# Cross-engine ordering on the shared projection/state PSUM bank, and spacer instructions after waits in the Vector and Pool streams of a hand-synchronised retention + FP4 FFN layer

A Trainium2 kernel in raw Bass, reviewed for correctness before it was run.

## The reference

~~~python
import numpy as np
import jax
import jax.numpy as jnp
def _softmax(x, axis=-1):
    return jax.nn.softmax(x, axis=axis)
def _gelu(x):
    return jax.nn.gelu(x, approximate=True)
def _silu(x):
    return jax.nn.silu(x)
def _sigmoid(x):
    return jax.nn.sigmoid(x)
def _layernorm(x, axis=-1, eps=1e-05):
    m = jnp.mean(x, axis=axis, keepdims=True)
    v = jnp.var(x, axis=axis, keepdims=True)
    return (x - m) / jnp.sqrt(v + eps)
def _scatter_add(tgt, idx, src, axis=0):
    return tgt.at[idx].add(src)
def _segment_sum(src, seg, n):
    return jax.ops.segment_sum(src, seg, n)
kernel_name = 'mk_seq_postln_d1_jaxref_r8_70216a'
def setup_inputs(seed: int=0):
    np.random.seed(seed)
    _w = jnp.asarray
    def _L0_attn_setup():
        import jax, jax.numpy as jnp
        import numpy as np
        H = 128
        NH = 8
        DQK = H // NH
        DV = 2 * H // NH
        VDIM = 2 * H
        B, L = (2, 256)
        EPS = 1e-05
        ROPE_BASE = 10000.0
        def rope(x):
            b, t, h, d = x.shape
            inv_freq = 1.0 / ROPE_BASE ** (jnp.arange(0, d, 2, dtype=jnp.float32) / d)
            ang = jnp.arange(t, dtype=jnp.float32)[:, None] * inv_freq[None, :]
            cos = jnp.cos(ang)[None, :, None, :]
            sin = jnp.sin(ang)[None, :, None, :]
            xp = x.reshape(b, t, h, d // 2, 2)
            x0, x1 = (xp[..., 0], xp[..., 1])
            out = jnp.stack([x0 * cos - x1 * sin, x1 * cos + x0 * sin], axis=-1)
            return out.reshape(b, t, h, d).astype(x.dtype)
        key = jax.random.key(seed)
        ks = jax.random.split(key, 6)
        def w(k, shape):
            lim = 2 ** (-2.5) * np.sqrt(6.0 / (shape[0] + shape[1]))
            return jax.random.uniform(k, shape, jnp.float32, -lim, lim)
        return {'hidden_states': jax.random.normal(ks[0], (B, L, H), jnp.float32), 'Wq': w(ks[1], (H, H)), 'Wk': w(ks[2], (H, H)), 'Wv': w(ks[3], (H, VDIM)), 'Wg': w(ks[4], (H, VDIM)), 'Wo': w(ks[5], (VDIM, H)), 'g_norm_w': jnp.ones((DV,), jnp.float32)}
    _L0_attn_in = _L0_attn_setup()
    def _L0_ffn_setup():
        import jax, jax.numpy as jnp
        import numpy as np
        BLOCK = 16
        _GRID = jnp.array([0.0, 0.5, 1.0, 1.5, 2.0, 3.0, 4.0, 6.0], dtype=jnp.float32)
        _MID = jnp.array([0.25, 0.75, 1.25, 1.75, 2.5, 3.5, 5.0], dtype=jnp.float32)
        def fp4_quant_dequant(x):
            shape = x.shape
            xb = x.reshape(shape[:-1] + (shape[-1] // BLOCK, BLOCK))
            scale = jnp.max(jnp.abs(xb), axis=-1, keepdims=True) / 6.0
            scale = jnp.maximum(scale, jnp.float32(1e-12))
            xn = xb / scale
            idx = jnp.searchsorted(_MID, jnp.abs(xn))
            q = _GRID[idx] * jnp.sign(xn) * scale
            return q.reshape(shape)
        def fp4_linear(x, w):
            xq = fp4_quant_dequant(x)
            wq = fp4_quant_dequant(w)
            return jnp.einsum('bsk,nk->bsn', xq, wq)
        key = jax.random.key(seed)
        k1, k2, k3, k4 = jax.random.split(key, 4)
        H, I = (128, 352)
        x = jax.random.normal(k1, (4, 512, H), dtype=jnp.float32)
        w_gate = jax.random.normal(k2, (I, H), dtype=jnp.float32) * 0.02
        w_up = jax.random.normal(k3, (I, H), dtype=jnp.float32) * 0.02
        w_down = jax.random.normal(k4, (H, I), dtype=jnp.float32) * 0.02
        return {'x': x, 'w_gate': w_gate, 'w_up': w_up, 'w_down': w_down}
    _L0_ffn_in = _L0_ffn_setup()
    _d = {'L0_attn_hidden_states': _L0_attn_in['hidden_states'], 'L0_attn_Wq': _L0_attn_in['Wq'], 'L0_attn_Wk': _L0_attn_in['Wk'], 'L0_attn_Wv': _L0_attn_in['Wv'], 'L0_attn_Wg': _L0_attn_in['Wg'], 'L0_attn_Wo': _L0_attn_in['Wo'], 'L0_attn_g_norm_w': _L0_attn_in['g_norm_w'], 'L0_ffn_w_gate': _L0_ffn_in['w_gate'], 'L0_ffn_w_up': _L0_ffn_in['w_up'], 'L0_ffn_w_down': _L0_ffn_in['w_down']}
    _x0 = _d['L0_attn_hidden_states']
    _d['L0_attn_hidden_states'] = jax.random.normal(jax.random.fold_in(jax.random.key(seed), 1), (1, 2048, 128), dtype=_x0.dtype)
    del _x0
    return _d
def reference(L0_attn_hidden_states, L0_attn_Wq, L0_attn_Wk, L0_attn_Wv, L0_attn_Wg, L0_attn_Wo, L0_attn_g_norm_w, L0_ffn_w_gate, L0_ffn_w_up, L0_ffn_w_down):
    def _L0_attn_ref(hidden_states, Wq, Wk, Wv, Wg, Wo, g_norm_w):
        import jax, jax.numpy as jnp
        import numpy as np
        H = 128
        NH = 8
        DQK = H // NH
        DV = 2 * H // NH
        VDIM = 2 * H
        B, L = (2, 256)
        EPS = 1e-05
        ROPE_BASE = 10000.0
        def rope(x):
            b, t, h, d = x.shape
            inv_freq = 1.0 / ROPE_BASE ** (jnp.arange(0, d, 2, dtype=jnp.float32) / d)
            ang = jnp.arange(t, dtype=jnp.float32)[:, None] * inv_freq[None, :]
            cos = jnp.cos(ang)[None, :, None, :]
            sin = jnp.sin(ang)[None, :, None, :]
            xp = x.reshape(b, t, h, d // 2, 2)
            x0, x1 = (xp[..., 0], xp[..., 1])
            out = jnp.stack([x0 * cos - x1 * sin, x1 * cos + x0 * sin], axis=-1)
            return out.reshape(b, t, h, d).astype(x.dtype)
        b, l, _ = hidden_states.shape
        q = (hidden_states @ Wq).reshape(b, l, NH, DQK)
        k = (hidden_states @ Wk).reshape(b, l, NH, DQK)
        v = (hidden_states @ Wv).reshape(b, l, NH, DV)
        q = rope(q)
        k = rope(k)
        q = jnp.transpose(q, (0, 2, 1, 3)).astype(jnp.float32)
        k = jnp.transpose(k, (0, 2, 1, 3)).astype(jnp.float32)
        v = jnp.transpose(v, (0, 2, 1, 3)).astype(jnp.float32)
        s = jnp.log2(1.0 - jnp.exp2(-5.0 - jnp.arange(NH, dtype=jnp.float32)))
        pos = jnp.arange(l, dtype=jnp.float32)
        diff = pos[:, None] - pos[None, :]
        decay = jnp.where(diff >= 0, jnp.exp2(diff[None] * s[:, None, None]), 0.0)
        scores = jnp.einsum('bhqd,bhkd,hqk->bhqk', q * DQK ** (-0.5), k, decay)
        o = jnp.einsum('bhqk,bhkd->bhqd', scores, v)
        o = jnp.transpose(o, (0, 2, 1, 3))
        o = o * jax.lax.rsqrt(jnp.mean(o * o, axis=-1, keepdims=True) + EPS) * g_norm_w
        g = hidden_states @ Wg
        o = o.reshape(b, l, VDIM) * (g * jax.nn.sigmoid(g))
        return o @ Wo
    def _L0_ffn_ref(x, w_gate, w_up, w_down):
        import jax, jax.numpy as jnp
        import numpy as np
        BLOCK = 16
        _GRID = jnp.array([0.0, 0.5, 1.0, 1.5, 2.0, 3.0, 4.0, 6.0], dtype=jnp.float32)
        _MID = jnp.array([0.25, 0.75, 1.25, 1.75, 2.5, 3.5, 5.0], dtype=jnp.float32)
        def fp4_quant_dequant(x):
            shape = x.shape
            xb = x.reshape(shape[:-1] + (shape[-1] // BLOCK, BLOCK))
            scale = jnp.max(jnp.abs(xb), axis=-1, keepdims=True) / 6.0
            scale = jnp.maximum(scale, jnp.float32(1e-12))
            xn = xb / scale
            idx = jnp.searchsorted(_MID, jnp.abs(xn))
            q = _GRID[idx] * jnp.sign(xn) * scale
            return q.reshape(shape)
        def fp4_linear(x, w):
            xq = fp4_quant_dequant(x)
            wq = fp4_quant_dequant(w)
            return jnp.einsum('bsk,nk->bsn', xq, wq)
        gate = fp4_linear(x, w_gate)
        y = fp4_linear(x, w_up)
        h = jax.nn.silu(gate) * y
        return fp4_linear(h, w_down)
    x = L0_attn_hidden_states
    x = _layernorm(x + _L0_attn_ref(x, L0_attn_Wq, L0_attn_Wk, L0_attn_Wv, L0_attn_Wg, L0_attn_Wo, L0_attn_g_norm_w), axis=-1)
    x = _layernorm(x + _L0_ffn_ref(x, L0_ffn_w_gate, L0_ffn_w_up, L0_ffn_w_down), axis=-1)
    return x
_drawn_inputs = setup_inputs
def setup_inputs(seed=0):
    import zlib
    import numpy as np
    out = dict(_drawn_inputs(seed))
    spreads = {'L0_attn_g_norm_w': (1.0, 0.6)}
    factors = {'L0_attn_Wq': 3.717,
     'L0_attn_Wk': 3.721,
     'L0_attn_Wv': 3.682,
     'L0_attn_Wg': 3.733,
     'L0_attn_Wo': 3.717,
     'L0_ffn_w_gate': 5.551,
     'L0_ffn_w_up': 5.286,
     'L0_ffn_w_down': 5.298}
    for name, (base, spread) in spreads.items():
        noise = np.random.default_rng([zlib.crc32(name.encode()), seed]).standard_normal(out[name].shape)
        drawn = base * np.exp(spread * noise) if base else spread * noise
        out[name] = jnp.asarray(drawn.astype(out[name].dtype))
    for name, factor in factors.items():
        out[name] = (out[name] * factor).astype(out[name].dtype)
    return out
~~~

## The kernel before

This version failed with a data race:

~~~text
PsumBankConflict: PSUM bank conflict (core 0): Activation READ(ps) and the earlier PE WRITE(ps) both use PSUM bank 4, partitions 0-31, and nothing orders them: the earlier instruction is PE instruction #2 and engine Activation is only synchronized with PE instructions through #1. Two engines may not access one 2048-byte PSUM bank within the same 32-partition quadrant at the same time, reads included and whether or not their bytes overlap (here partitions 0-127 on PE and 0-127 on Activation): the bank is one single-ported RAM per partition and the hardware does not arbitrate. On trn2 the NEFF runs to completion and NRT reports TRAINIUM_NC_ERROR_TYPE_PSUM_COLLISION (NRT_EXEC_COMPLETED_WITH_ERR, code 1004), a colliding read can return corrupted data and a colliding Activation or DVE write is mostly dropped; measured for every pairing of a PE write, an Activation read or write and a DVE read or write in one block, clean across quadrants and across banks. Order the two with a semaphore wait, or put them on different banks. (neuron-cc's scheduler fences such pairs, in a pass concourse does not run; Tile serializes the accesses to each PSUM bank.)
Prior Instruction I-159 :  PE Matmult wait:S[d_x1]>=16 out=[dt.float32@ps_set+2304:[[4096, 128], [1, 128]]] in=[dt.float32@ident_set:[[128, 128], [1, 128]], dt.float32@x_in_set+128:[[256, 128], [1, 128]]] start_tensor_calc=True stop_tensor_calc=True is_transpose=True tile_size=(128, 128) tile_position=(0, 0)  update:S[xT_pe]++1
[cut]
~~~

~~~python
import numpy as np
import concourse.bass as bass
from concourse import mybir
from contextlib import ExitStack
T = 2048
H = 128
NH = 8
DQK = H // NH
VD = 2 * H
DV = VD // NH
I = 352
IP = 384
C = 128
NC = T // C
BLK = 16
XB = H // BLK
HB = I // BLK
EPS = 1e-5
WR = 88
WT = I // WR
MAGIC = 2.0 ** 22 * (1 + 2.0 ** -7)
NUDGE = 1.0 + 2.0 ** -22
ROPE = ["cos", "sin"]
ROPEADD = ["first", "second"]
QMASK = ["even", "odd"]
STATE = ["masked", "next"]
RMS = ["sum", "mean"]
RMSP = ["rstd", "gate"]
LN = ["sum", "stats", "aggr", "eps", "norm"]
QUANT = ["amax", "scale", "nudged", "inv", "ratio", "plus", "grid"]
def at(stage, step, c):
    return c * len(stage) + (stage.index(step) + 1)
def constants():
    f = np.float32
    inv = (1.0 / f(10000.0) ** (np.arange(0, DQK, 2, dtype=f) / f(DQK))).astype(f)
    ang = (np.arange(T, dtype=f)[:, None] * inv[None, :]).astype(f).astype(np.float64)
    lg = np.log1p(-np.exp2(-5.0 - np.arange(NH)))
    i = (np.arange(T) % C)[:, None]
    dec = np.stack([np.exp(i * lg) * DQK ** -0.5, np.exp(-i * lg)], 1)
    tab = np.empty((T, 2, 2, NH, DQK // 2))
    for n, fn in enumerate((np.cos, np.sin)):
        tab[:, n] = fn(ang)[:, None, None, :] * dec[:, :, :, None]
    row = np.arange(128)
    head = 2 * (row // 32) + (row % 16) // 8
    g = np.exp(C * lg[head])
    cst = np.zeros((128, VD + 3))
    cst[:, :VD] = (head[:, None] == np.arange(VD)[None, :] // DV) * g[:, None]
    cst[:, VD] = g
    cst[:, VD + 1] = head % 2 == 0
    cst[:, VD + 2] = head % 2 == 1
    return tab.reshape(T, 256).astype(f), cst.astype(f)
def seq_postln_kernel(nc, x, wq, wk, wv, wg, wo, gw, w_gate, w_up, w_down, tab, cst, out):
    f32, bf16 = mybir.dt.float32, mybir.dt.bfloat16
    ALU, ACT, AX = mybir.AluOpType, mybir.ActivationFunctionType, mybir.AxisListType
    with ExitStack() as ctx:
        def sb(name, *shape, dt=f32):
            return ctx.enter_context(nc.sbuf_tensor(name, list(shape), dt))
        def sem(name):
            return ctx.enter_context(nc.semaphore(name))
        w_nat = sb("w_nat", 128, 2, H)
        w_qk = sb("w_qk", 128, 256)
        w_vg = sb("w_vg", 128, 2, VD)
        wo_nat = sb("wo_nat", 128, 2, H)
        wo_s = sb("wo_s", 128, 2, H)
        gnw = sb("gnw", 128, 1)
        ident = sb("ident", 128, 128)
        causal = sb("causal", 128, 128)
        consts = sb("consts", 128, VD + 3)
        state_mask, decay, even, odd = (consts[:, :VD], consts[:, VD:VD + 1],
                                        consts[:, VD + 1:VD + 2], consts[:, VD + 2:VD + 3])
        minus_half = sb("minus_half", 128, NH)
        wgu_nat = sb("wgu_nat", WR, 2 * WT * H)
        wd_nat = sb("wd_nat", 128, I)
        wgu_q = sb("wgu_q", WR, 2 * WT * H)
        wd_q = sb("wd_q", 128, IP)
        wgu_T = sb("wgu_T", 128, 2, I)
        wd_T = sb("wd_T", 128, 3, H)
        wr_ratio = sb("wr_ratio", 128, 2 * WT * H)
        wr_magic = sb("wr_magic", 128, 2 * WT * H, dt=bf16)
        wr_plus = sb("wr_plus", 128, 2 * WT * H)
        wr_small = sb("wr_small", 128, 4, 64)
        x_in = sb("x_in", 128, 2, H)
        x_res = sb("x_res", 128, 2, H)
        tabs = sb("tabs", 128, 2, 256)
        xT = sb("xT", 128, 2, C)
        v_sb = sb("v_sb", 128, 2, VD)
        silu_g = sb("silu_g", 128, 2, VD)
        rope_c = sb("rope_c", 128, 2, 256)
        rope_s = sb("rope_s", 128, 2, 256)
        qk = sb("qk", 128, 2, 256)
        qkT = sb("qkT", 128, 2, 256)
        q_eo = sb("q_eo", 128, 2, 2, C)
        probs = sb("probs", 128, 2, NH, C)
        raw = sb("raw", 128, 2, 4, C)
        S = sb("S", 128, 2, VD)
        Um = sb("Um", 128, VD)
        o_sq = sb("o_sq", 128, 2, VD)
        ss = sb("ss", 128, 2, NH)
        ms = sb("ms", 128, 2, NH)
        rstd_h = sb("rstd_h", 128, 2, NH)
        gate_o = sb("gate_o", 128, 2, VD)
        y = sb("y", 128, 2, VD)
        yT = sb("yT", 128, 2, 2, C)
        r = [sb(f"r{n}", 128, 2, H) for n in (1, 2)]
        stats = [sb(f"stats{n}", 128, 2, 6) for n in (1, 2)]
        mv = [sb(f"mv{n}", 128, 2, 2) for n in (1, 2)]
        veps = [sb(f"veps{n}", 128, 2, 1) for n in (1, 2)]
        rstd = [sb(f"rstd{n}", 128, 2, 1) for n in (1, 2)]
        x1 = sb("x1", 128, 2, H)
        x2 = sb("x2", 128, 2, H)
        xs = sb("xs", 128, 2, 4, XB)
        x_ratio = sb("x_ratio", 128, H)
        x_magic = sb("x_magic", 128, H, dt=bf16)
        x_plus = sb("x_plus", 128, H)
        x_grid = sb("x_grid", 128, 2, H)
        xq = sb("xq", 128, 2, H)
        xqT = sb("xqT", 128, 2, C)
        silu_h = sb("silu_h", 128, 2, I)
        h = sb("h", 128, 2, I)
        hs = sb("hs", 128, 2, 4, HB)
        h_ratio = sb("h_ratio", 128, I)
        h_magic = sb("h_magic", 128, I, dt=bf16)
        h_plus = sb("h_plus", 128, I)
        h_grid = sb("h_grid", 128, 2, I)
        hq = sb("hq", 128, 2, IP)
        hT = sb("hT", 128, 2, 3, C)
        ps = ctx.enter_context(nc.psum_tensor("ps", [128, 8, 512], f32))
        sc_ps = ps[:, 0:4, 0:256]
        qkT_ps = ps[:, 0, 256:512]
        gate_ps = ps[:, 1, 0:I]
        up_ps = ps[:, 2, 0:I]
        xqT_ps = ps[:, 3, 256:384]
        qk_ps = ps[:, 4, 0:256]
        xT_ps = ps[:, 4, 256:384]
        U_ps = ps[:, 4, 256:512]
        o_ps = ps[:, 5, 0:VD]
        yT_ps = ps[:, 6, 0:256]
        att_ps = ps[:, 6, 256:384]
        hT_ps = ps[:, 6, 0:384]
        down_ps = ps[:, 6, 384:512]
        vg_ps = ps[:, 7, :]
        d_x, d_tab, d_res, d_out = ([sem(f"{n}{p}") for p in range(2)] for n in ("d_x", "d_tab", "d_res", "d_out"))
        d_w1, d_w2, d_w3, d_cst = sem("d_w1"), sem("d_w2"), sem("d_w3"), sem("d_cst")
        c_pool, c_ident, c_wqk, c_wo, c_zero = (sem("c_pool"), sem("c_ident"), sem("c_wqk"), sem("c_wo"),
                                                sem("c_zero"))
        wquant_v, wmagic_a, wq_done, wT_pe, wT_act = (sem("wquant_v"), sem("wmagic_a"), sem("wq_done"),
                                                      sem("wT_pe"), sem("wT_act"))
        hmagic_a, xmagic_a = sem("hmagic_a"), sem("xmagic_a")
        xT_pe, proj_pe, qkT_pe, sc_pe, o_pe, U_pe = (sem("xT_pe"), sem("proj_pe"), sem("qkT_pe"),
                                                     sem("sc_pe"), sem("o_pe"), sem("U_pe"))
        yT_pe, att_pe, xqT_pe, gu_pe, hT_pe, down_pe = (sem("yT_pe"), sem("att_pe"), sem("xqT_pe"),
                                                        sem("gu_pe"), sem("hT_pe"), sem("down_pe"))
        xT_act, vg_act, qkT_act, raw_act, sq_act, yT_act, xqT_act, silu_act, hT_act = (
            sem("xT_act"), sem("vg_act"), sem("qkT_act"), sem("raw_act"), sem("sq_act"), sem("yT_act"),
            sem("xqT_act"), sem("silu_act"), sem("hT_act"))
        rope_v, probs_v, state_v, rms_v, y_v, ln1_v, ln2_v, h_v, xquant_v, hquant_v = (
            sem("rope_v"), sem("probs_v"), sem("state_v"), sem("rms_v"), sem("y_v"), sem("ln1_v"),
            sem("ln2_v"), sem("h_v"), sem("xquant_v"), sem("hquant_v"))
        rope_p, qmask_p, probs_p, rms_p, ln1_p, ln2_p, xq_p, hq_p = (
            sem("rope_p"), sem("qmask_p"), sem("probs_p"), sem("rms_p"), sem("ln1_p"), sem("ln2_p"),
            sem("xq_p"), sem("hq_p"))
        def pipeline(eng, slot):
            for s in range(-2, 4):
                slot(s // 2, s % 2)
            with eng.Fori(2, NC // 2 - 1) as k:
                slot(k, 0, loop=True)
                slot(k, 1, loop=True)
            for s in range(NC - 2, NC + 3):
                slot(s // 2, s % 2)
        def has(c, loop):
            return loop or 0 <= c < NC
        def landed(k, p, ahead):
            return 16 * (k + (p + ahead) // 2 + 1)
        block = ctx.enter_context(nc.Block())
        @block.sync
        def _(sp):
            def load_x(c, p, reuse):
                if reuse:
                    sp.wait_ge(xT_pe, c - 1)
                sp.dma_start(x_in[:, p, :], x[bass.ds(c * C, C), :]).then_inc(d_x[p], 16)
            def load_tab(c, p, reuse):
                if reuse:
                    sp.wait_ge(rope_v, at(ROPE, "sin", c - 2))
                sp.dma_start(tabs[:, p, :], tab[bass.ds(c * C, C), :]).then_inc(d_tab[p], 16)
            def load_res(c, p, reuse):
                if reuse:
                    sp.wait_ge(ln1_v, at(LN, "sum", c - 2))
                sp.dma_start(x_res[:, p, :], x[bass.ds(c * C, C), :]).then_inc(d_res[p], 16)
            load_x(0, 0, False)
            sp.dma_start(w_nat[:, 0, :], wq).then_inc(d_w1, 16)
            sp.dma_start(w_nat[:, 1, :], wk).then_inc(d_w1, 16)
            load_x(1, 1, False)
            load_tab(0, 0, False)
            load_tab(1, 1, False)
            load_x(2, 0, True)
            load_res(0, 0, False)
            load_x(3, 1, True)
            load_tab(2, 0, True)
            load_res(1, 1, False)
            load_tab(3, 1, True)
            with sp.Fori(2, NC // 2) as k:
                for j in range(2):
                    c = 2 * k + j
                    load_x(c, j, True)
                    load_res(c - 2, j, True)
                    load_tab(c, j, True)
            load_res(NC - 2, 0, True)
            load_res(NC - 1, 1, True)
            for p in range(2):
                sp.wait_ge(d_out[p], 16 * NC // 2)
        @block.tensor
        def _(pe):
            mm = nc.tensor.matmul
            def weights():
                pe.wait_ge(wq_done, 2)
                for n, dst in enumerate((gate_ps, up_ps)):
                    for t in range(WT):
                        k = (n * WT + t) * H
                        last = nc.tensor.transpose(dst[:, t * WR:(t + 1) * WR], wgu_q[:, k:k + H],
                                                   ident[0:WR, 0:WR])
                for t in range(3):
                    last = nc.tensor.transpose(ps[:, 3, t * 128:(t + 1) * 128],
                                               wd_q[:, t * 128:(t + 1) * 128], ident[:])
                last.then_inc(wT_pe, 1)
                pe.wait_ge(wT_act, 3)
            def slot(k, p, loop=False):
                s = 2 * k + p
                if has(s - 2, loop):
                    c = s - 2
                    pe.wait_ge(xq_p, c + 1)
                    nc.tensor.transpose(xqT_ps, xq[:, p, :], ident[:]).then_inc(xqT_pe, 1)
                    pe.wait_ge(xqT_act, c + 1)
                    mm(gate_ps, xqT[:, p, :], wgu_T[:, 0, :], start=True, stop=True)
                    mm(up_ps, xqT[:, p, :], wgu_T[:, 1, :], start=True, stop=True).then_inc(gu_pe, 1)
                if has(s, loop):
                    pe.wait_ge(rope_p, at(ROPEADD, "second", s))
                    nc.tensor.transpose(qkT_ps[:, 0:C], qk[:, p, 0:128], ident[:])
                    nc.tensor.transpose(qkT_ps[:, C:2 * C], qk[:, p, 128:256], ident[:]).then_inc(qkT_pe, 1)
                if has(s + 2, loop):
                    c = s + 2
                    if not loop and c == 0:
                        pe.wait_ge(c_ident, 1)
                    pe.wait_ge(d_x[p], landed(k, p, 2))
                    if loop or s >= 1:
                        pe.wait_ge(state_v, at(STATE, "masked", s - 1))
                    nc.tensor.transpose(xT_ps, x_in[:, p, :], ident[:]).then_inc(xT_pe, 1)
                if has(s + 1, loop):
                    c, q = s + 1, 1 - p
                    if not loop and c == 0:
                        pe.wait_ge(d_w2, 32)
                        pe.wait_ge(c_wqk, 1)
                    pe.wait_ge(xT_act, c + 2 if loop or c + 1 < NC else c + 1)
                    if loop or c >= 1:
                        pe.wait_ge(vg_act, c)
                    mm(vg_ps, xT[:, q, :], w_vg[:].rearrange("p a b -> p (a b)"), start=True, stop=True)
                    mm(qk_ps, xT[:, q, :], w_qk[:], start=True, stop=True).then_inc(proj_pe, 1)
                if has(s - 1, loop):
                    c, q = s - 1, 1 - p
                    pe.wait_ge(y_v, c + 1)
                    nc.tensor.transpose(yT_ps[:, 0:C], y[:, q, 0:128], ident[:])
                    nc.tensor.transpose(yT_ps[:, C:2 * C], y[:, q, 128:256], ident[:]).then_inc(yT_pe, 1)
                    if not loop and c == 0:
                        pe.wait_ge(c_wo, 1)
                    pe.wait_ge(yT_act, c + 1)
                    mm(att_ps, yT[:, q, 0, :], wo_s[:, 0, :], start=True, stop=False)
                    mm(att_ps, yT[:, q, 1, :], wo_s[:, 1, :], start=False, stop=True).then_inc(att_pe, 1)
                if has(s, loop):
                    pe.wait_ge(qmask_p, at(QMASK, "odd", s))
                    if loop or s >= 2:
                        pe.wait_ge(silu_act, s - 1)
                        pe.wait_ge(h_v, s - 1)
                    for e in range(2):
                        for pr in range(4):
                            rows = slice(32 * pr, 32 * pr + 32)
                            last = mm(sc_ps[:, pr, e * C:(e + 1) * C], qkT[rows, p, C:2 * C],
                                      q_eo[rows, p, e, :], start=True, stop=True)
                    last.then_inc(sc_pe, 1)
                    if not loop and s == 0:
                        pe.wait_ge(c_zero, 1)
                    else:
                        pe.wait_ge(state_v, at(STATE, "next", s - 1))
                    mm(o_ps, qkT[:, p, 0:C], S[:, p, :], start=True, stop=False)
                    pe.wait_ge(vg_act, s + 1)
                    mm(U_ps, qk[:, p, 128:256], v_sb[:, p, :], start=True, stop=True).then_inc(U_pe, 1)
                    pe.wait_ge(probs_v, s + 1)
                    for n in range(NH):
                        if n == 4:
                            pe.wait_ge(probs_p, s + 1)
                        last = mm(o_ps[:, n * DV:(n + 1) * DV], probs[:, p, n, :],
                                  v_sb[:, p, n * DV:(n + 1) * DV], start=False, stop=n == NH - 1)
                    last.then_inc(o_pe, 1)
                if not loop and s == 1:
                    weights()
                if has(s - 2, loop):
                    c = s - 2
                    pe.wait_ge(hq_p, c + 1)
                    if loop or s - 1 < NC:
                        pe.wait_ge(ln1_v, at(LN, "sum", s - 1))
                    for t in range(3):
                        last = nc.tensor.transpose(hT_ps[:, t * C:(t + 1) * C],
                                                   hq[:, p, t * 128:(t + 1) * 128], ident[:])
                    last.then_inc(hT_pe, 1)
                    pe.wait_ge(hT_act, c + 1)
                    for t in range(3):
                        last = mm(down_ps, hT[:, p, t, :], wd_T[:, t, :], start=t == 0, stop=t == 2)
                    last.then_inc(down_pe, 1)
            pipeline(pe, slot)
        @block.scalar
        def _(act):
            copy = lambda o, i: nc.scalar.activation(o, i, ACT.Copy)
            def magic(dst, ratio, quant_v, magic_a, c):
                act.wait_ge(quant_v, at(QUANT, "ratio", c))
                nc.scalar.activation(dst, ratio, ACT.Abs, scale=MAGIC).then_inc(magic_a, 1)
            act.dma_start(w_vg[:, 0, :], wv).then_inc(d_w2, 16)
            act.dma_start(w_vg[:, 1, :], wg).then_inc(d_w2, 16)
            act.dma_start(consts[:], cst).then_inc(d_cst, 16)
            act.dma_start(wgu_nat[:, 0:WT * H].rearrange("p (t k) -> p t k", k=H),
                          w_gate.rearrange("(t p) k -> p t k", p=WR)).then_inc(d_w3, 16)
            act.dma_start(wgu_nat[:, WT * H:].rearrange("p (t k) -> p t k", k=H),
                          w_up.rearrange("(t p) k -> p t k", p=WR)).then_inc(d_w3, 16)
            act.dma_start(wd_nat[:], w_down).then_inc(d_w3, 16)
            act.dma_start(wo_nat[:], wo.rearrange("(a p) n -> p a n", p=128)).then_inc(d_w3, 16)
            for n in range(4):
                act.dma_start(gnw[32 * n:32 * n + 32, :], gw.rearrange("(p a) -> p a", a=1)).then_inc(d_w3, 16)
            act.wait_ge(d_w1, 32)
            for n in range(2):
                for half in range(2):
                    last = copy(w_qk[:, n * H:(n + 1) * H].rearrange("p (r h ef) -> p r h ef", r=4, h=2)[:, :, half, :],
                                w_nat[:, n, :].rearrange("p (r ef h) -> p r ef h", r=4, h=2)[:, :, :, half])
                    if (n, half) == (1, 1):
                        last.then_inc(c_wqk, 1)
            def slot(k, p, loop=False):
                s = 2 * k + p
                q = 1 - p
                if has(s - 2, loop):
                    c = s - 2
                    act.wait_ge(xqT_pe, c + 1)
                    copy(xqT[:, p, :], xqT_ps).then_inc(xqT_act, 1)
                if has(s, loop):
                    act.wait_ge(qkT_pe, s + 1)
                    copy(qkT[:, p, :], qkT_ps).then_inc(qkT_act, 1)
                if has(s + 2, loop):
                    act.wait_ge(xT_pe, s + 3)
                    copy(xT[:, p, :], xT_ps).then_inc(xT_act, 1)
                if has(s - 2, loop):
                    c = s - 2
                    act.wait_ge(gu_pe, c + 1)
                    nc.scalar.activation(silu_h[:, p, :], gate_ps, ACT.Silu).then_inc(silu_act, 1)
                if has(s + 1, loop):
                    c = s + 1
                    act.wait_ge(proj_pe, c + 1)
                    if loop or c >= 2:
                        act.wait_ge(rms_p, at(RMSP, "gate", c - 2))
                    nc.scalar.activation(silu_g[:, q, :], vg_ps[:, VD:], ACT.Silu)
                    copy(v_sb[:, q, :], vg_ps[:, 0:VD]).then_inc(vg_act, 1)
                if has(s - 3, loop):
                    c = s - 3
                    act.wait_ge(ln2_v, at(LN, "norm", c))
                    act.dma_start(out[bass.ds(c * C, C), :], x2[:, q, :]).then_inc(d_out[q], 16)
                if has(s - 1, loop):
                    c = s - 1
                    act.wait_ge(yT_pe, c + 1)
                    copy(yT[:, q, :, :].rearrange("p a b -> p (a b)"), yT_ps).then_inc(yT_act, 1)
                if has(s - 2, loop):
                    magic(h_magic[:], h_ratio[:], hquant_v, hmagic_a, s - 2)
                if has(s, loop):
                    act.wait_ge(sc_pe, s + 1)
                    copy(raw[:, p, :, :].rearrange("p (b e) q -> p b (e q)", b=2), sc_ps[:, 2:4, :]).then_inc(raw_act, 1)
                    act.wait_ge(o_pe, s + 1)
                    nc.scalar.activation(o_sq[:, p, :], o_ps, ACT.Square).then_inc(sq_act, 1)
                if has(s - 2, loop):
                    c = s - 2
                    act.wait_ge(hT_pe, c + 1)
                    copy(hT[:, p, :, :].rearrange("p a b -> p (a b)"), hT_ps).then_inc(hT_act, 1)
                if has(s - 1, loop):
                    magic(x_magic[:], x_ratio[:], xquant_v, xmagic_a, s - 1)
                if not loop and s == 0:
                    magic(wr_magic[0:WR, :], wr_ratio[0:WR, :], wquant_v, wmagic_a, 0)
                if not loop and s == 1:
                    magic(wr_magic[:, 0:I], wr_ratio[:, 0:I], wquant_v, wmagic_a, 1)
                    act.wait_ge(wT_pe, 1)
                    copy(wgu_T[:, 0, :], gate_ps).then_inc(wT_act, 1)
                    copy(wgu_T[:, 1, :], up_ps).then_inc(wT_act, 1)
                    copy(wd_T[:].rearrange("p a b -> p (a b)"), ps[:, 3, 0:384]).then_inc(wT_act, 1)
            pipeline(act, slot)
        @block.vector
        def _(dve):
            vec = nc.vector
            def quant_head(src, blocks, small, count, c):
                vec.tensor_reduce(small[0], src, AX.X, ALU.max, apply_absolute_value=True).then_inc(count, 1)
                dve.wait_ge(count, at(QUANT, "amax", c))
                vec.tensor_scalar(small[1], small[0], -1.0 / 6.0, -1e-12, ALU.mult, ALU.min).then_inc(count, 1)
                vec.tensor_scalar(small[2], small[0], NUDGE / 6.0, 1e-12 * NUDGE, ALU.mult, ALU.max).then_inc(count, 1)
            def quant_inv(small, count, c):
                dve.wait_ge(count, at(QUANT, "nudged", c))
                vec.reciprocal(small[3], small[2]).then_inc(count, 1)
            def quant_ratio(src, small, ratio, count, c):
                dve.wait_ge(count, at(QUANT, "inv", c))
                vec.tensor_tensor(ratio, src, small[3].unsqueeze(2).to_broadcast(src.shape), ALU.mult).then_inc(count, 1)
            def quant_plus(ratio, magic, plus, magic_a, count, c):
                dve.wait_ge(magic_a, c + 1)
                vec.scalar_tensor_tensor(plus, magic, MAGIC, ratio, ALU.max, ALU.add).then_inc(count, 1)
            def quant_grid(magic, plus, grid, count, c):
                dve.wait_ge(count, at(QUANT, "plus", c))
                vec.scalar_tensor_tensor(grid, magic, MAGIC, plus, ALU.max, ALU.subtract).then_inc(count, 1)
            def quant_weights(src, rows, cols, dst, turn):
                count = wquant_v
                nb = cols // BLK
                b = lambda a: a.rearrange("p (n k) -> p n k", k=BLK)
                small = [wr_small[0:rows, n, 0:nb] for n in range(4)]
                ratio, magic, plus = (a[0:rows, 0:cols] for a in (wr_ratio, wr_magic, wr_plus))
                quant_head(b(src), nb, small, count, turn)
                quant_inv(small, count, turn)
                quant_ratio(b(src), small, b(ratio), count, turn)
                quant_plus(ratio, magic, plus, wmagic_a, count, turn)
                quant_grid(magic, plus, ratio, count, turn)
                dve.wait_ge(count, at(QUANT, "grid", turn))
                vec.tensor_tensor(b(dst), b(ratio), small[1].unsqueeze(2).to_broadcast([rows, nb, BLK]),
                                  ALU.mult).then_inc(wq_done, 1)
            xb = lambda a: a.rearrange("p (n k) -> p n k", k=BLK)
            qkv = lambda a, n: a.rearrange("p (g h ef) -> p g h ef", g=8, h=2)
            def ln_head(n, c, p, ps_in, res, ln_v):
                vec.tensor_tensor(r[n][:, p, :], ps_in, res, ALU.add).then_inc(ln_v, 1)
                dve.wait_ge(ln_v, at(LN, "sum", c))
                vec.bn_stats(stats[n][:, p, :], r[n][:, p, :]).then_inc(ln_v, 1)
            def ln_aggr(n, c, p, ln_v):
                dve.wait_ge(c_ident, 2)
                dve.wait_ge(ln_v, at(LN, "stats", c))
                vec.bn_aggr(mv[n][:, p, :], stats[n][:, p, :]).then_inc(ln_v, 1)
            def ln_eps(n, c, p, ln_v):
                dve.wait_ge(ln_v, at(LN, "aggr", c))
                vec.tensor_scalar(veps[n][:, p, :], mv[n][:, p, 1:2], EPS, None, ALU.add).then_inc(ln_v, 1)
            def ln_norm(n, c, p, dst, ln_v, ln_p):
                dve.wait_ge(ln_p, c + 1)
                vec.tensor_scalar(dst, r[n][:, p, :], mv[n][:, p, 0:1], rstd[n][:, p, :],
                                  ALU.subtract, ALU.mult).then_inc(ln_v, 1)
            vec.memset(S[:, 0, :], 0.0).then_inc(c_zero, 1)
            vec.memset(hq[:, :, I:], 0.0)
            vec.memset(wd_q[:, I:], 0.0)
            dve.wait_ge(d_w3, 16 * 8)
            vec.tensor_scalar(wo_s[:], wo_nat[:], gnw[:, 0:1], None, ALU.mult).then_inc(c_wo, 1)
            dve.wait_ge(c_ident, 2)
            dve.wait_ge(d_cst, 16)
            def slot(k, p, loop=False):
                s = 2 * k + p
                q = 1 - p
                smallx = [xs[:, q, n, :] for n in range(4)]
                smallh = [hs[:, p, n, :] for n in range(4)]
                f1, f2, f3 = has(s - 1, loop), has(s - 2, loop), has(s - 3, loop)
                if f3:
                    c = s - 3
                    dve.wait_ge(down_pe, c + 1)
                    ln_head(1, c, q, down_ps, x1[:, q, :], ln2_v)
                if f2:
                    c = s - 2
                    dve.wait_ge(silu_act, c + 1)
                    vec.tensor_tensor(h[:, p, :], up_ps, silu_h[:, p, :], ALU.mult).then_inc(h_v, 1)
                if f3:
                    ln_aggr(1, s - 3, q, ln2_v)
                if f2:
                    c = s - 2
                    dve.wait_ge(h_v, c + 1)
                    quant_head(xb(h[:, p, :]), HB, smallh, hquant_v, c)
                if f3:
                    ln_eps(1, s - 3, q, ln2_v)
                if f2:
                    quant_inv(smallh, hquant_v, s - 2)
                if f1:
                    c = s - 1
                    dve.wait_ge(rms_p, at(RMSP, "gate", c))
                    vec.tensor_tensor(y[:, q, :], o_ps, gate_o[:, q, :], ALU.mult).then_inc(y_v, 1)
                if f2:
                    quant_ratio(xb(h[:, p, :]), smallh, xb(h_ratio[:]), hquant_v, s - 2)
                if has(s + 1, loop):
                    c = s + 1
                    dve.wait_ge(proj_pe, c + 1)
                    dve.wait_ge(d_tab[q], landed(k, p, 1))
                    src = qk_ps.rearrange("p (g h ef) -> p g h ef", g=8, h=2)
                    for n, dst, inc in ((0, rope_c, "cos"), (1, rope_s, "sin")):
                        t = tabs[:, q, n * 128:(n + 1) * 128].rearrange("p (g ef) -> p g ef", g=8)
                        vec.tensor_tensor(dst[:, q, :].rearrange("p (g h ef) -> p g h ef", g=8, h=2), src,
                                          t.unsqueeze(2).to_broadcast([128, 8, 2, 16]), ALU.mult).then_inc(rope_v, 1)
                if f3:
                    c = s - 3
                    if loop or c >= 2:
                        dve.wait_ge(d_out[q], landed(k, p, -5))
                    ln_norm(1, c, q, x2[:, q, :], ln2_v, ln2_p)
                if f1:
                    c = s - 1
                    dve.wait_ge(att_pe, c + 1)
                    dve.wait_ge(d_res[q], landed(k, p, -1))
                    ln_head(0, c, q, att_ps, x_res[:, q, :], ln1_v)
                if f2:
                    quant_plus(h_ratio[:], h_magic[:], h_plus[:], hmagic_a, hquant_v, s - 2)
                if f1:
                    ln_aggr(0, s - 1, q, ln1_v)
                if f2:
                    quant_grid(h_magic[:], h_plus[:], h_grid[:, p, :], hquant_v, s - 2)
                if f1:
                    ln_eps(0, s - 1, q, ln1_v)
                if has(s, loop):
                    dve.wait_ge(sc_pe, s + 1)
                    vec.tensor_tensor(probs[:, p, 0:4, :].rearrange("p (b e) q -> p b e q", b=2),
                                      sc_ps[:, 0:2, :].rearrange("p b (e q) -> p b e q", e=2),
                                      causal[:].unsqueeze(1).unsqueeze(1).to_broadcast([128, 2, 2, C]),
                                      ALU.mult).then_inc(probs_v, 1)
                if f1:
                    c = s - 1
                    ln_norm(0, c, q, x1[:, q, :], ln1_v, ln1_p)
                    dve.wait_ge(ln1_v, at(LN, "norm", c))
                    quant_head(xb(x1[:, q, :]), XB, smallx, xquant_v, c)
                if has(s, loop) and (loop or s < NC - 1):
                    dve.wait_ge(U_pe, s + 1)
                    vec.tensor_tensor(Um[:], U_ps, state_mask, ALU.mult).then_inc(state_v, 1)
                if f1:
                    quant_inv(smallx, xquant_v, s - 1)
                if has(s, loop) and (loop or s < NC - 1):
                    dve.wait_ge(state_v, at(STATE, "masked", s))
                    vec.scalar_tensor_tensor(S[:, q, :], S[:, p, :], decay, Um[:], ALU.mult, ALU.add).then_inc(state_v, 1)
                if f1:
                    quant_ratio(xb(x1[:, q, :]), smallx, xb(x_ratio[:]), xquant_v, s - 1)
                if has(s, loop):
                    dve.wait_ge(sq_act, s + 1)
                    vec.tensor_reduce(ss[:, p, :], o_sq[:, p, :].rearrange("p (h d) -> p h d", d=DV), AX.X,
                                      ALU.add).then_inc(rms_v, 1)
                if has(s, loop):
                    dve.wait_ge(rms_v, at(RMS, "sum", s))
                    vec.tensor_scalar(ms[:, p, :], ss[:, p, :], 1.0 / DV, EPS, ALU.mult, ALU.add).then_inc(rms_v, 1)
                if f1:
                    quant_plus(x_ratio[:], x_magic[:], x_plus[:], xmagic_a, xquant_v, s - 1)
                    quant_grid(x_magic[:], x_plus[:], x_grid[:, q, :], xquant_v, s - 1)
                if not loop and s == 0:
                    dve.wait_ge(d_w3, 16 * 8)
                    quant_weights(wgu_nat[:], WR, 2 * WT * H, wgu_q[:], 0)
                if not loop and s == 1:
                    quant_weights(wd_nat[:], 128, I, wd_q[:, 0:I], 1)
            pipeline(dve, slot)
        @block.gpsimd
        def _(pool):
            gp = nc.gpsimd
            gp.memset(ident[:], 0.0).then_inc(c_pool, 1)
            gp.memset(causal[:], 1.0).then_inc(c_pool, 1)
            gp.memset(minus_half[:], -0.5).then_inc(c_pool, 1)
            pool.wait_ge(c_pool, 3)
            gp.affine_select(out=ident[:], in_=ident[:], compare_op=ALU.not_equal, fill=1.0, base=0,
                             pattern=[[-1, 128]], channel_multiplier=1).then_inc(c_ident, 1)
            gp.affine_select(out=causal[:], in_=causal[:], compare_op=ALU.is_ge, fill=0.0, base=0,
                             pattern=[[1, 128]], channel_multiplier=-1).then_inc(c_ident, 1)
            pool.wait_ge(d_cst, 16)
            def slot(k, p, loop=False):
                s = 2 * k + p
                q = 1 - p
                if has(s - 3, loop):
                    c = s - 3
                    pool.wait_ge(ln2_v, at(LN, "eps", c))
                    gp.tensor_tensor(rstd[1][:, q, :], veps[1][:, q, :], minus_half[:, 0:1], ALU.pow).then_inc(ln2_p, 1)
                if has(s, loop):
                    pool.wait_ge(d_cst, 16)
                    pool.wait_ge(qkT_act, s + 1)
                    for e, mask in enumerate((even, odd)):
                        gp.tensor_scalar(q_eo[:, p, e, :], qkT[:, p, 0:C], mask, 1.0, ALU.mult,
                                         ALU.mult).then_inc(qmask_p, 1)
                if has(s + 1, loop):
                    c = s + 1
                    pool.wait_ge(rope_v, at(ROPE, "sin", c))
                    if loop or c >= 2:
                        pool.wait_ge(U_pe, c - 1)
                    v4 = lambda a: a[:, q, :].rearrange("p (g h ef) -> p g h ef", g=8, h=2)
                    for half, op in enumerate((ALU.subtract, ALU.add)):
                        gp.tensor_tensor(v4(qk)[:, :, half, :], v4(rope_c)[:, :, half, :],
                                         v4(rope_s)[:, :, 1 - half, :], op).then_inc(rope_p, 1)
                if has(s - 1, loop):
                    c = s - 1
                    pool.wait_ge(ln1_v, at(LN, "eps", c))
                    gp.tensor_tensor(rstd[0][:, q, :], veps[0][:, q, :], minus_half[:, 0:1], ALU.pow).then_inc(ln1_p, 1)
                if has(s, loop):
                    pool.wait_ge(d_cst, 16)
                    pool.wait_ge(raw_act, s + 1)
                    gp.affine_select(out=probs[:, p, 4:8, :], in_=raw[:, p, :, :], compare_op=ALU.is_ge, fill=0.0,
                                     base=0, pattern=[[0, 4], [1, C]], channel_multiplier=-1).then_inc(probs_p, 1)
                if has(s - 2, loop):
                    c = s - 2
                    pool.wait_ge(hquant_v, at(QUANT, "grid", c))
                    gp.tensor_tensor(hq[:, p, 0:I].rearrange("p (n k) -> p n k", k=BLK),
                                     h_grid[:, p, :].rearrange("p (n k) -> p n k", k=BLK),
                                     hs[:, p, 1, :].unsqueeze(2).to_broadcast([128, HB, BLK]), ALU.mult).then_inc(hq_p, 1)
                if has(s - 1, loop):
                    c = s - 1
                    pool.wait_ge(xquant_v, at(QUANT, "grid", c))
                    gp.tensor_tensor(xq[:, q, :].rearrange("p (n k) -> p n k", k=BLK),
                                     x_grid[:, q, :].rearrange("p (n k) -> p n k", k=BLK),
                                     xs[:, q, 1, :].unsqueeze(2).to_broadcast([128, XB, BLK]), ALU.mult).then_inc(xq_p, 1)
                if has(s, loop):
                    pool.wait_ge(rms_v, at(RMS, "mean", s))
                    gp.tensor_tensor(rstd_h[:, p, :], ms[:, p, :], minus_half[:], ALU.pow).then_inc(rms_p, 1)
                    pool.wait_ge(rms_p, at(RMSP, "rstd", s))
                    gp.tensor_tensor(gate_o[:, p, :].rearrange("p (h d) -> p h d", d=DV),
                                     silu_g[:, p, :].rearrange("p (h d) -> p h d", d=DV),
                                     rstd_h[:, p, :].unsqueeze(2).to_broadcast([128, NH, DV]), ALU.mult).then_inc(rms_p, 1)
            pipeline(pool, slot)
_INS = ["L0_attn_hidden_states", "L0_attn_Wq", "L0_attn_Wk", "L0_attn_Wv", "L0_attn_Wg", "L0_attn_Wo",
        "L0_attn_g_norm_w", "L0_ffn_w_gate", "L0_ffn_w_up", "L0_ffn_w_down"]
def kernel(**inputs):
    import concourse.bacc as bacc
    from concourse.bass_utils import run_bass_kernel_spmd
    nc = bacc.Bacc("TRN2", target_bir_lowering=False, num_devices=1)
    tab, cst = constants()
    arrays = {f"in_{n}": np.ascontiguousarray(inputs[n]) for n in _INS}
    arrays["in_L0_attn_hidden_states"] = arrays["in_L0_attn_hidden_states"].reshape(T, H)
    arrays["rope_tables"], arrays["masks"] = tab, cst
    args = [nc.dram_tensor(n, a.shape, mybir.dt.from_np(a.dtype), kind="ExternalInput").ap()
            for n, a in arrays.items()]
    out = nc.dram_tensor("out", (T, H), mybir.dt.float32, kind="ExternalOutput").ap()
    seq_postln_kernel(nc, *args, out)
    r = run_bass_kernel_spmd(nc, [arrays], core_ids=[0])
    return r.results[0]["out"].reshape(1, T, H)
~~~

## The change

The kernel runs a chunked retention block and an FP4-quantised FFN as a five-engine software pipeline over sixteen 128-token chunks, with hand-placed semaphores. This revision orders every use of PSUM bank 4, which holds `qk_ps`, `xT_ps` and `U_ps`. The second prologue transpose now waits for ScalarE's first `xT` copy, and the `U_ps` matmul waits until VectorE has read the next chunk's `qk_ps`. Repeated waits on setup semaphores inside the slots give way to a `sem_inc` on `waited_v` or `waited_p` after the real wait.

~~~diff
--- before.py
+++ after.py
@@ -145,8 +145,9 @@
                                                 sem("c_zero"))
         wquant_v, wmagic_a, wq_done, wT_pe, wT_act = (sem("wquant_v"), sem("wmagic_a"), sem("wq_done"),
                                                       sem("wT_pe"), sem("wT_act"))
         hmagic_a, xmagic_a = sem("hmagic_a"), sem("xmagic_a")
+        waited_v, waited_p = sem("waited_v"), sem("waited_p")
         xT_pe, proj_pe, qkT_pe, sc_pe, o_pe, U_pe = (sem("xT_pe"), sem("proj_pe"), sem("qkT_pe"),
                                                      sem("sc_pe"), sem("o_pe"), sem("U_pe"))
         yT_pe, att_pe, xqT_pe, gu_pe, hT_pe, down_pe = (sem("yT_pe"), sem("att_pe"), sem("xqT_pe"),
                                                         sem("gu_pe"), sem("hT_pe"), sem("down_pe"))
@@ -239,8 +240,10 @@
                 if has(s + 2, loop):
                     c = s + 2
                     if not loop and c == 0:
                         pe.wait_ge(c_ident, 1)
+                    if not loop and c == 1:
+                        pe.wait_ge(xT_act, 1)
                     pe.wait_ge(d_x[p], landed(k, p, 2))
                     if loop or s >= 1:
                         pe.wait_ge(state_v, at(STATE, "masked", s - 1))
                     nc.tensor.transpose(xT_ps, x_in[:, p, :], ident[:]).then_inc(xT_pe, 1)
@@ -280,8 +283,10 @@
                     else:
                         pe.wait_ge(state_v, at(STATE, "next", s - 1))
                     mm(o_ps, qkT[:, p, 0:C], S[:, p, :], start=True, stop=False)
                     pe.wait_ge(vg_act, s + 1)
+                    if loop or s + 1 < NC:
+                        pe.wait_ge(rope_v, at(ROPE, "sin", s + 1))
                     mm(U_ps, qk[:, p, 128:256], v_sb[:, p, :], start=True, stop=True).then_inc(U_pe, 1)
                     pe.wait_ge(probs_v, s + 1)
                     for n in range(NH):
                         if n == 4:
@@ -423,10 +428,10 @@
                 vec.tensor_tensor(r[n][:, p, :], ps_in, res, ALU.add).then_inc(ln_v, 1)
                 dve.wait_ge(ln_v, at(LN, "sum", c))
                 vec.bn_stats(stats[n][:, p, :], r[n][:, p, :]).then_inc(ln_v, 1)
             def ln_aggr(n, c, p, ln_v):
-                dve.wait_ge(c_ident, 2)
                 dve.wait_ge(ln_v, at(LN, "stats", c))
+                dve.sem_inc(waited_v, 1)
                 vec.bn_aggr(mv[n][:, p, :], stats[n][:, p, :]).then_inc(ln_v, 1)
             def ln_eps(n, c, p, ln_v):
                 dve.wait_ge(ln_v, at(LN, "aggr", c))
                 vec.tensor_scalar(veps[n][:, p, :], mv[n][:, p, 1:2], EPS, None, ALU.add).then_inc(ln_v, 1)
@@ -554,10 +559,10 @@
                     c = s - 3
                     pool.wait_ge(ln2_v, at(LN, "eps", c))
                     gp.tensor_tensor(rstd[1][:, q, :], veps[1][:, q, :], minus_half[:, 0:1], ALU.pow).then_inc(ln2_p, 1)
                 if has(s, loop):
-                    pool.wait_ge(d_cst, 16)
                     pool.wait_ge(qkT_act, s + 1)
+                    pool.sem_inc(waited_p, 1)
                     for e, mask in enumerate((even, odd)):
                         gp.tensor_scalar(q_eo[:, p, e, :], qkT[:, p, 0:C], mask, 1.0, ALU.mult,
                                          ALU.mult).then_inc(qmask_p, 1)
                 if has(s + 1, loop):
@@ -573,10 +578,10 @@
                     c = s - 1
                     pool.wait_ge(ln1_v, at(LN, "eps", c))
                     gp.tensor_tensor(rstd[0][:, q, :], veps[0][:, q, :], minus_half[:, 0:1], ALU.pow).then_inc(ln1_p, 1)
                 if has(s, loop):
-                    pool.wait_ge(d_cst, 16)
                     pool.wait_ge(raw_act, s + 1)
+                    pool.sem_inc(waited_p, 1)
                     gp.affine_select(out=probs[:, p, 4:8, :], in_=raw[:, p, :, :], compare_op=ALU.is_ge, fill=0.0,
                                      base=0, pattern=[[0, 4], [1, C]], channel_multiplier=-1).then_inc(probs_p, 1)
                 if has(s - 2, loop):
                     c = s - 2
~~~

## The check

The check is the build for the chip, then a run in the instruction-level simulator with its race detector on. The run must end, and the outputs must be finite and agree with the reference within bounds. The ways it can end:

A. it passes
B. a data race: two accesses to the same memory (SBUF, PSUM or DRAM) that nothing orders, a PSUM bank conflict among them
C. a semaphore race: a wait that different increments can meet, or an increment or clear that is not ordered with a wait and can change what the wait sees
D. deadlock or hang: instructions wait on each other for ever, whether the build finds the cycle, the simulator stops, or the run times out
E. NaN or inf turns up in an output or on the way
F. wrong values: finite, but they differ from the reference by more than the check allows
G. a read of memory that was never written or still holds another tile's data, or an access out of bounds
H. the build refuses the kernel: no space, an operand or instruction that the hardware rules do not allow, or a check of the builder such as low-precision accumulation
I. the chip stops the program with an error

## The review, before the run

The previous run stopped at PE's second transpose, so nothing later had been proven. All banks and buffers need tracing.

**Bank 4 (`qk_ps`, `xT_ps`, `U_ps`), the riskiest.**
- Prologue: xT(0) is written in slot -2. xT(1) now follows `pe.wait_ge(xT_act, 1)`, and qk(0) follows `xT_act >= 2`.
- In slot 0, xT(2) comes after `rope_p` "second" of chunk 0, hence after both rope reads. qk(1) needs `xT_act >= 3`. U(0) needs `rope_v >= 4`, the second read of qk(1).
- Steady state: Um(s-1) → `state_v` "masked" → xT(s+2) → `xT_act` s+3 → qk(s+1) → `rope_v` "sin" s+1 → U(s) → Um(s). Each hand-over has a wait.
- Tail, slot 14: no xT transpose runs, so the "masked" wait is skipped before qk(15). PE has already waited `xq_p` 13. That follows `quant_grid` of DVE slot 13, which is later in program order than Um(13).
- Tail, slot 15: U(15) skips the rope wait, but `rope_p` for chunk 15 and "next" 14 cover both earlier readers.

**Other banks.**
- Bank 0: the qkT copy precedes scores through `qkT_act` → `qmask_p`. The next qkT follows `probs_v`.
- Banks 1 and 2: scores wait `silu_act` and `h_v` at s-1. Gate and up follow `probs_v` and `probs_p`. In slot 17 no score step ran in slot 16, but `xqT_act` 16 and `hq_p` 15 stand in.
- Bank 3: `xqT_act`, `probs_p`, and `wT_act >= 3` after the weights.
- Bank 5: `y_v` s precedes o(s), and `y` follows `sq_act` through `rms_v` and `rms_p`.
- Bank 6: the read of `down_ps` precedes `y` in DVE order, and yT waits `y_v`. hT waits `ln1_v` "sum". In slot 17 `hq_p` 16 covers the last overlap.
- Bank 7: `vg_act`.
- - Outside bank 5, ScalarE and VectorE reads of one bank are ordered through the same PE steps.

**Deadlock.** The new rope wait adds no cycle. The same slot already waits `probs_v` s+1, and DVE issues both rope products before `probs`. The `xT_act >= 1` wait depends only on the first transpose and the ScalarE preamble.

**Counts.**
- LN has 5 increments per chunk, QUANT 7, and ROPE, QMASK, STATE and RMSP 2 each. All match `at`.
- `landed(k,p,2)` gives 16(k+2) for chunk 2k+2+p, which is correct. Offsets 1, -1 and -5 check on both parities.
- Each DMA semaphore shared by parity is drained before its slot is refilled. `d_w3` has eight transfers and waits for 128; `d_out` ends at 128 each.
- Loop trips k=2..6 cover slots 4 to 13.

**Buffer reuse.**
- `qk` waits `U_pe`, and `silu_g` waits `rms_p`.
- `x2` waits `d_out`, and `S[:, q]` is written after `U_pe`.
- The single-buffered `x_magic` and `h_magic` are rewritten only after a later `ratio`, which follows the last grid read.
- `hq` and `wd_q` padding is zeroed.
- Same-engine read-after-write on VectorE has a wait in every case traced.

**Dropped waits.** Pool waits `d_cst` once before its slots, and DVE waits `c_ident` and `d_cst` before its own. `ln_aggr` needs neither. The real waits on `ln_v`, `qkT_act` and `raw_act` remain. `waited_v` and `waited_p` receive 32 increments each and have no waiter.

**Numerics.** For a ratio in [2^e, 2^(e+1)), the bf16 `MAGIC` product has fp32 spacing 2^(e-1), with a floor of 0.5 below 1. That reproduces the grid 0 to 6, and the 2^-7 margin keeps negative ratios in their binade. Near a binade edge both spacings round to the same value. `grid` is negated and multiplied by the negative scale. Head layout, decay and causal direction agree. Rounding near an FP4 midpoint can flip a few values.

**Least trust.** The `sem_inc` spacers deserve the least, since they rest on the builder accepting them, and after them the FP4 midpoint sensitivity.

A 0.77, B 0.08, C 0.02, D 0.02, E 0.01, F 0.05, G 0.01, H 0.03, I 0.01

Forecast: A.

## The result

The version passed the check.

## Why

The earlier run decides one place. Its message names a write at `ps_set+2304`, and 4 × 512 + 256 = 2304 is `xT_ps`, in bank 4. The input `x_in_set+128` is the p = 1 half. In slot -2 PE issues only the transpose for chunk 0. The projection is skipped there because `has(-1)` is false, so its wait on `xT_act` is skipped too. Slot -1 then opens with the transpose for chunk 1, which is PE's second instruction, while ScalarE may still be reading chunk 0. The new `pe.wait_ge(xT_act, 1)` closes this.

The gap existed only there. From slot -1 on, each slot's projection runs `pe.wait_ge(xT_act, c + 2 if loop or c + 1 < NC else c + 1)`. That covers the ScalarE copy of the newest transpose before the next slot writes `xT_ps` again. The added wait cannot hang: ScalarE's copy in slot -2 needs only its weight preamble and `xT_pe` at 1.

The second addition orders VectorE's two reads of `qk_ps` for chunk s+1 before the write of `U_ps` in slot s. In the old code the waits between the projection of chunk s+1 and that matmul were those of the `yT_ps`, `att_ps` and score steps, `state_v` "next" s-1 (`c_zero` in slot 0) and `vg_act` s+1. In slots 0 to 2 VectorE reaches every event behind them before it reads chunk s+1, or they come from other engines without passing through those reads. In slots 3 to 14 `yT_act` s already ordered the pair by an indirect path: ScalarE copies `yT_ps` after its wait on `ln2_v` "norm" s-3, which VectorE increments in slot s after both reads. The second wait therefore closes a gap in slots 0 to 2 and makes the order direct in the later ones. `probs_v` s+1 would have covered the reads, but it is waited for after the matmul.

The value is `at(ROPE, "sin", s + 1)` = 2s + 4, which is 4 at slot 0 and 32 at slot 14. Three small slips would break it (none run):
- "cos" would give 2s + 3 and, in slots 0 to 2, let the write start during the second read.
- Chunk s + 2 would hang. PE's wait in slot s comes in code before PE's projection of chunk s + 2 in slot s + 1, and VectorE's rope products need that projection.
- Without the guard `s + 1 < NC`, slot 15 would wait for 34 when only 32 increments exist.

The tail of bank 4 rests on indirect waits. In slot 14 no transpose runs, so no wait on "masked" 13 precedes the projection of chunk 15. PE has by then passed `pe.wait_ge(xq_p, c + 1)` with the value 13. That follows VectorE's grid step at the end of slot 13, which comes after the read of `U_ps` for chunk 13. In slot 15 `rope_p` for chunk 15 and `state_v` "next" 14 cover both earlier readers.

The removed waits lose no ordering. `pool.wait_ge(d_cst, 16)` still stands before Pool's `slot`, and VectorE still waits for `c_ident` and `d_cst` before its own. `waited_v` and `waited_p` have one incrementing engine each and no waiter, so no wait can be met by the wrong increment.

The evidence does not settle three things. No run has the first wait without the second, so whether the detector would have stopped at `U_ps` is open. The one run without the `sem_inc` spacers had the repeated setup waits in their place and stopped on the data race, so their need is not shown. The pass gives no margin for the output error.

## On a chip

The code's FP4 steps depend on values that may lie near a midpoint, and the Trainium skill's "ScalarE: Activation LUTs" says that table results are approximations and not exact in fp32. Nothing shown compares the simulator's `Silu`, or Pool's `pow`, with the chip bit for bit, so a few quantised values could differ there. Speed on the chip is not shown either.

## The review in hindsight

The review was right, and the deciding step was its walk round bank 4 as a closed chain: "Um(s-1) → `state_v` "masked" → xT(s+2) → `xT_act` s+3 → qk(s+1) → `rope_v` "sin" s+1 → U(s) → Um(s)". It then checked the slots where a link drops out, and found for slot 14 that `xq_p` 13 stands in for the missing "masked" wait. That is a place where a steady-state argument alone would have been too weak.

It also closed the two side risks of the edit by line: the dropped setup waits are repeated before each engine's slots, and the new rope wait adds no cycle. Its reason for the second, that the same slot already waits for `probs_v` s+1, is incomplete, since that wait stands after the `U_ps` matmul; the code shows no step ahead of the rope products that needs that matmul.

Another statement is loose. "The previous run stopped at PE's second transpose" names the earlier of the two accesses; the message reports ScalarE's read as the access that conflicted with it. This does not affect the forecast.

The least trust went to the builder's acceptance of the `sem_inc` lines. That was a fair doubt, since no text shown spoke for them, and the build took them.

## What to carry to other kernels

When several tensors share one PSUM bank, list every write and read of the bank in order and name the wait at each hand-over; as the tool message says, disjoint bytes in one bank and quadrant still conflict. Repeat the list for the first and last trips of a software pipeline, where a skipped step takes its wait with it, as the projection's `xT_act` wait was missing in slot -2. When a wait on a later stage's semaphore is added, work out its value at both ends against the total of increments, and check that nothing behind the wait must run first.
